# A change to a kernel

A Trainium2 kernel in Tile. Each change is traced through the code before it is run; then its result is given, and at the end why.

## The inputs

The reference program's inputs, by name, type and shape:

~~~text
L0_attn_a_x: float32 [8, 512, 256]
L0_attn_a_W_q: float32 [256, 256]
L0_attn_a_W_k: float32 [256, 256]
L0_attn_a_W_v: float32 [256, 256]
L0_attn_b_q_w: float32 [16, 64, 256]
L0_attn_b_q_b: float32 [16, 1, 64]
L0_attn_b_k_w: float32 [16, 64, 256]
L0_attn_b_k_b: float32 [16, 1, 64]
L0_attn_b_v_w: float32 [16, 64, 256]
L0_attn_b_v_b: float32 [16, 1, 64]
L0_attn_b_l_w: float32 [256, 1024]
L0_attn_b_l_b: float32 [1, 256]
L0_ffn_W_r: float32 [256, 256]
L0_ffn_W_k: float32 [256, 256]
L0_ffn_W_v: float32 [256, 256]
L0_ffn_mu_r: float32 [256]
L0_ffn_mu_k: float32 [256]
~~~

## The kernel

This version passes the check below.

~~~python
from contextlib import ExitStack
import concourse.bass as bass
import concourse.tile as tile
from concourse import mybir
from concourse._compat import with_exitstack
from concourse.masks import make_identity
F32 = mybir.dt.float32
AF = mybir.ActivationFunctionType
ALU = mybir.AluOpType
AX = mybir.AxisListType
P = 128
B, S, D = 8, 512, 256
H, HD = 16, 64
NT = S // P
KC = D // P
NP = H // 2
HS = S // 2
LN_EPS = 1e-5
NORM_EPS = 1e-12
BANK = 1.72
FFN = 1.1 + 6 * BANK
FAST = BANK / 2
BANKS = 4
X_LANDS = 12.0
PASS = {"T": 0.3, "A": 0.1, "V": 0.1, "G": 0.1}
class Steps:
    def __init__(self, gen, due, lead):
        self.gen, self.due, self.rank = gen, due, due - lead
        self.advance(None)
    def advance(self, end):
        try:
            step = self.gen.send(end)
        except StopIteration:
            self.live = False
            return
        self.live = True
        self.on, self.cost, self.ready = step[:3]
        self.gate = step[3] if len(step) > 3 else -1
        self.mark = step[4] if len(step) > 4 else None
class Order:
    def __init__(self):
        self.free = {"T": 0.0, "A": 0.0, "V": 0.0, "G": 0.0}
        self.chains, self.period, self.spent = [], -1, 0.0
        self.marks = {None: 0.0}
        self.banks, self.current = [], None
    @property
    def now(self):
        return self.free["T"]
    def add(self, gen, due, lead=0):
        self.chains.append(Steps(gen, due, lead))
    def place(self, on, us, ready):
        self.free[on] = max(self.free[on], ready) + us
        return self.free[on] + PASS[on]
    def take(self):
        while not self.vacant():
            self.run(self.banks[-BANKS])
        self.banks.append(self.current)
    def give(self):
        self.banks = [None if c is self.current else c for c in self.banks]
    def vacant(self):
        return len(self.banks) < BANKS or self.banks[-BANKS] is None
    def start(self, c):
        return max(c.ready, self.free[c.on], self.marks[c.mark])
    def run(self, c):
        if c.on == "T":
            self.spent += c.cost
        end = self.place(c.on, c.cost, max(c.ready, self.marks[c.mark]))
        outer, self.current = self.current, c
        c.advance(end)
        self.current = outer
        if not c.live:
            self.chains.remove(c)
    def able(self, most=99.0):
        return [
            c for c in self.chains
            if c.mark in self.marks and c.gate <= self.period
            and (c.on != "T" or c.cost <= most and self.vacant())
        ]
    def first(self, a):
        c = min(a, key=self.start)
        same = [d for d in a if d.on == c.on and self.start(d) <= self.start(c) + 0.4]
        return min(same, key=lambda d: (d not in self.banks, d.rank))
    def fill(self, budget=0.0, slack=1.0):
        begin = self.spent
        late = {"V": slack, "A": slack, "G": slack + 2.0}
        while True:
            a = [
                c for c in self.able(2 * (budget - (self.spent - begin)))
                if (self.start(c) <= self.now + 0.2 if c.on == "T"
                    else self.start(c) + c.cost <= self.now + late[c.on])
            ]
            if not a:
                return
            self.run(self.first(a))
    def until(self, period):
        while any(c.due <= period for c in self.chains):
            self.run(self.first(self.able()))
    def finish(self):
        self.period = 10**6
        while self.chains:
            self.run(self.first(self.able()))
@with_exitstack
def kernel_body(ctx: ExitStack, tc: tile.TileContext, a: dict, out: bass.AP):
    nc = tc.nc
    const = ctx.enter_context(tc.tile_pool(name="const", bufs=1))
    res = ctx.enter_context(tc.tile_pool(name="res", bufs=4))
    one = ctx.enter_context(tc.tile_pool(name="one", bufs=1))
    two = ctx.enter_context(tc.tile_pool(name="two", bufs=2))
    small = ctx.enter_context(tc.tile_pool(name="small", bufs=8))
    epool = ctx.enter_context(tc.tile_pool(name="epool", bufs=6))
    cpool = ctx.enter_context(tc.tile_pool(name="cpool", bufs=6))
    heads = ctx.enter_context(tc.tile_pool(name="heads", bufs=3))
    parts = ctx.enter_context(tc.tile_pool(name="parts", bufs=2))
    ps_sc = ctx.enter_context(tc.tile_pool(name="ps_sc", bufs=2, space=bass.MemoryType.PSUM))
    ps_mm = ctx.enter_context(tc.tile_pool(name="ps_mm", bufs=BANKS, space=bass.MemoryType.PSUM))
    ctx.enter_context(tc.manual_schedule())
    order = Order()
    x, asked = {}, {}
    def load_x(b, queues=None):
        x[b] = res.tile([P, NT, D], F32, tag="x", name=f"x_{b}")
        asked[b] = order.now
        rows = a["x"][b].rearrange("(t p) d -> p t d", p=P)
        if queues is None:
            nc.sync.dma_start(out=x[b], in_=rows)
        else:
            for t in range(NT):
                queues[t % len(queues)].dma_start(out=x[b][:, t, :], in_=rows[:, t, :])
            asked[b] -= X_LANDS
    def weight(name, shape, queue):
        t = const.tile(shape, F32, tag=name, name=name)
        queue.dma_start(out=t, in_=a[name])
        return t
    load_x(0, [nc.sync, nc.scalar])
    wkv = const.tile([P, KC, 2 * D], F32, tag="wkv", name="wkv")
    for kc in range(KC):
        (nc.sync, nc.scalar)[kc].dma_start(out=wkv[:, kc, :], in_=a["wkv"][:, kc, :])
    load_x(1)
    wq = weight("wq", [P, KC, D], nc.scalar)
    mu = weight("mu", [P, 2, KC], nc.gpsimd)
    fk = weight("fk", [P, KC, D], nc.sync)
    fr = weight("fr", [P, KC, D], nc.scalar)
    fv = weight("fv", [P, KC, D], nc.sync)
    ident = const.tile([P, P], F32, tag="ident", name="ident")
    make_identity(nc, ident)
    neg_half = const.tile([P, 4], F32, tag="neg_half", name="neg_half")
    nc.gpsimd.memset(neg_half, -0.5)
    mean_s = const.tile([P, P], F32, tag="mean_s", name="mean_s")
    nc.gpsimd.memset(mean_s, 1.0 / S)
    bias = const.tile([P, 2, NP], F32, tag="bias", name="bias")
    nc.gpsimd.dma_start(out=bias[:, 0, :], in_=a["qb"])
    nc.gpsimd.dma_start(out=bias[:, 1, :], in_=a["kb"])
    aq = weight("aq", [P, KC, H * HD], nc.sync)
    ak = weight("ak", [P, KC, H * HD], nc.scalar)
    av = weight("av", [P, KC, H * HD], nc.sync)
    vb = const.tile([P, H * HD], F32, tag="vb", name="vb")
    lb = const.tile([P, 1, D], F32, tag="lb", name="lb")
    dbias = const.tile([P, 2, NP // 2], F32, tag="dbias", name="dbias")
    dvb = const.tile([P, 2, 2 * P], F32, tag="dvb", name="dvb")
    nc.gpsimd.dma_start(out=vb, in_=a["vb"].partition_broadcast(P))
    nc.gpsimd.dma_start(out=lb[:, 0, :], in_=a["lb"].partition_broadcast(P))
    def bank(name):
        order.take()
        return ps_mm.tile([P, 512], F32, tag="mm", name=name)
    sets = {}
    def buffers(own):
        if own not in sets:
            s = {
                n: one.tile([P, 2, 512], F32, tag=f"{n}{own}", name=f"{n}{own}")
                for n in ("xn", "xr", "xk")
            }
            s["ka"], s["r"] = s["xn"], s["xk"]
            s["xp"] = one.tile([P, 2, KC, HS + 1], F32, tag=f"xp{own}", name=f"xp{own}")
            nc.gpsimd.memset(s["xp"][:, 0, :, 0:1], 0.0)
            sets[own] = s
        return sets[own]
    def chunks(t, h):
        return t[:, h, :].rearrange("p (k s) -> p k s", k=KC)
    def tiles(t, h):
        return t[:, h, :].rearrange("p (t d) -> p t d", t=2)
    def normed_t(src, name, s, h, dst, ready, gate=-1):
        ready = yield "V", 1.15, ready
        mv = small.tile([P, 2, 2], F32, tag="mv", name=f"mv_{name}_{h}")
        for u in range(2):
            st = small.tile([P, 6], F32, tag="st", name=f"st_{name}_{h}_{u}")
            nc.vector.bn_stats(st, src[:, 2 * h + u, :])
            nc.vector.bn_aggr(mv[:, u, :], st)
        ready = yield "G", 0.95, ready
        rstd = small.tile([P, 2], F32, tag="rstd", name=f"rstd_{name}_{h}")
        nc.gpsimd.tensor_scalar(rstd, mv[:, :, 1], LN_EPS, 1.0, ALU.add, ALU.mult)
        nc.gpsimd.tensor_tensor(rstd, rstd, neg_half[:, :2], ALU.pow)
        ready = yield "V", 0.72, ready
        xn = tiles(s["xn"], h)
        for u in range(2):
            nc.vector.tensor_scalar(
                xn[:, u, :], src[:, 2 * h + u, :], mv[:, u, 0:1], rstd[:, u : u + 1],
                ALU.subtract, ALU.mult,
            )
        ready = yield "T", 0.55, ready, gate
        ps = bank(f"tr_{name}_{h}").rearrange("p (k s) -> p k s", k=KC)
        for kc in range(KC):
            for u in range(2):
                nc.tensor.transpose(
                    ps[:, kc, u * P : (u + 1) * P], xn[:, u, kc * P : (kc + 1) * P], ident
                )
        ready = yield "A", 0.65, ready
        to = dst()
        if h == 0 and to is None:
            nc.scalar.copy(s["xp"][:, 1, :, 0:1], ps[:, :, HS - 1 : HS])
        if to is None:
            to = s["xp"][:, h, :, 1:]
        nc.scalar.copy(to, ps)
        order.give()
        order.marks[name, h] = ready
        return ready
    def rows(name, lhs, rhs):
        ps = bank(name)
        n = len(lhs)
        for u in range(2):
            for i in range(n):
                nc.tensor.matmul(
                    ps[:, u * D : (u + 1) * D],
                    lhsT=lhs[i][:, u * P : (u + 1) * P],
                    rhs=rhs[i],
                    start=(i == 0),
                    stop=(i == n - 1),
                )
        return ps
    def chunks_of(w):
        return [w[:, kc, :] for kc in range(KC)]
    def half_of(xb, h):
        return xb[:, 2 * h : 2 * h + 2, :].rearrange("p t d -> p (t d)")
    def ffn(xb, name, s, h, ready, add_on):
        ready = yield from normed_t(xb, name, s, h, lambda: None, ready)
        ready = yield "G", 1.05, ready, -1, (name, 0)
        xp = s["xp"][:, h]
        xr, xk = chunks(s["xr"], h), chunks(s["xk"], h)
        nc.gpsimd.tensor_tensor(xr, xp[:, :, 1:], xp[:, :, :HS], ALU.subtract)
        for i, dst in ((1, xk), (0, xr)):
            ready = yield "V", 0.84, ready
            for kc in range(KC):
                nc.vector.scalar_tensor_tensor(
                    dst[:, kc, :], xr[:, kc, :], mu[:, i, kc : kc + 1], xp[:, kc, :HS],
                    ALU.mult, ALU.add,
                )
            if i == 1:
                mixed = ready
        done = yield "T", BANK, mixed
        ps = bank(f"k_{name}_{h}")
        for dc in range(KC):
            for kc in range(KC):
                nc.tensor.matmul(
                    ps[:, dc * HS : (dc + 1) * HS], lhsT=fk[:, kc, dc * P : (dc + 1) * P],
                    rhs=xk[:, kc, :], start=(kc == 0), stop=(kc == KC - 1),
                )
        done = yield "A", 0.6, done
        ka, r = s["ka"][:, h, :], s["r"][:, h, :]
        nc.scalar.activation(ka, ps, AF.Relu)
        squared = yield "V", 0.7, done
        nc.vector.scalar_tensor_tensor(ka, ps, 0.5, ka, ALU.mult, ALU.mult)
        order.give()
        ready = yield "T", BANK, ready
        ps = rows(f"r_{name}_{h}", chunks_of(xr), chunks_of(fr))
        yield "A", 0.6, ready
        nc.scalar.activation(r, ps, AF.Tanh, scale=0.5)
        order.give()
        ready = yield "T", BANK, squared
        ps = rows(f"o_{name}_{h}", chunks_of(chunks(s["ka"], h)), chunks_of(fv))
        ready = yield "V", 0.7, ready
        nc.vector.scalar_tensor_tensor(r, r, 1.0, ps, ALU.add, ALU.mult)
        order.give()
        return (yield from add_to(xb, h, r, ready, add_on))
    def add_to(xb, h, r, ready, add_on):
        ready = yield *(("V", 0.7) if add_on is nc.vector else ("G", 1.3)), ready
        xt = half_of(xb, h)
        add_on.tensor_tensor(xt, xt, r, ALU.add)
        return ready
    xta, vh, fronts = {}, {}, set()
    halves, means = {}, {}
    def both(key):
        halves[key] = halves.get(key, 0) + 1
        return halves[key] == 2
    def add_front(b):
        if b < B and (b < 2 or b - 1 in fronts) and b in x:
            for h in range(2):
                order.add(linear(b, h), *due_of(b))
    def due_of(b):
        return (-1 if b == 0 else NP * b - 4), NP
    def adder(b):
        return nc.vector if b < 2 else nc.gpsimd
    def power(dst, src, b, h, i, ready):
        ready = yield "G", 0.95, ready
        nc.gpsimd.tensor_scalar(dst, src, NORM_EPS**2, 1.0, ALU.max, ALU.mult)
        nc.gpsimd.tensor_tensor(dst, dst, neg_half[:, :2], ALU.pow)
        return ready
    def linear(b, h):
        xb, s = x[b], buffers(b == 1)
        ready = yield from normed_t(
            xb, f"a{b}", s, h, lambda: s["xp"][:, h, :, 1:], asked[b] + X_LANDS
        )
        xt, kv = s["xp"][:, h, :, 1:], tiles(s["ka"], h)
        ss = small.tile([P, 2], F32, tag="ss", name=f"ssk_{b}_{h}")
        arrived = ready
        for u in range(2):
            ready = yield "T", BANK, arrived
            ps = bank(f"kv_{b}_{h}_{u}")
            for kc in range(KC):
                nc.tensor.matmul(
                    ps, lhsT=xt[:, kc, u * P : (u + 1) * P], rhs=wkv[:, kc, :],
                    start=(kc == 0), stop=(kc == KC - 1),
                )
            ready = yield "A", 0.96, ready
            vs = two.tile([P, D], F32, tag="av", name=f"av_{b}_{h}_{u}")
            nc.scalar.copy(vs, ps[:, D:])
            sq = one.tile([P, D], F32, tag="sq", name=f"sqk_{b}_{h}_{u}")
            nc.scalar.activation(sq, ps[:, :D], AF.Square, accum_out=ss[:, u : u + 1])
            if u == 1:
                order.add(queries(b, h), *due_of(b))
            ready = yield "V", 0.42, ready
            nc.vector.tensor_mul(kv[:, u, :], ps[:, :D], vs)
            order.give()
        rn = small.tile([P, 2], F32, tag="rn", name=f"rnk_{b}_{h}")
        ready = yield from power(rn, ss, b, h, 0, ready)
        for u in range(2):
            ready = yield "V", 0.45, ready
            if b not in means:
                means[b] = kv[:, u, :]
                nc.vector.tensor_scalar(means[b], kv[:, u, :], rn[:, u : u + 1], None, ALU.mult)
            else:
                nc.vector.scalar_tensor_tensor(
                    means[b], kv[:, u, :], rn[:, u : u + 1], means[b], ALU.mult, ALU.add
                )
        if both(f"a{b}"):
            order.add(mean(b, ready), *due_of(b))
    def queries(b, h):
        s = buffers(b == 1)
        xt = s["xp"][:, h, :, 1:]
        ready = yield "T", BANK, order.marks[f"a{b}", h]
        ps = rows(f"q_{b}_{h}", chunks_of(xt), chunks_of(wq))
        ready = yield "A", 1.8, ready
        ss = small.tile([P, 2], F32, tag="ss", name=f"ssq_{b}_{h}")
        for u in range(2):
            sq = one.tile([P, D], F32, tag="sq", name=f"sqq_{b}_{h}_{u}")
            nc.scalar.activation(
                sq, ps[:, u * D : (u + 1) * D], AF.Square, accum_out=ss[:, u : u + 1]
            )
        nc.scalar.copy(s["r"][:, h, :], ps)
        order.give()
        rn = small.tile([P, 2], F32, tag="rnq", name=f"rnq_{b}_{h}")
        ready = yield from power(rn, ss, b, h, 1, ready)
        halves[b, h] = rn
        order.marks["q", b, h] = ready
    def mean(b, ready):
        ready = yield "T", 0.43, ready
        ps = bank(f"gf_{b}")
        nc.tensor.matmul(ps[:, :D], lhsT=mean_s, rhs=means[b], start=True, stop=True)
        ready = yield "A", 0.4, ready
        gf = one.tile([P, D], F32, tag="gf", name=f"gf_{b}")
        nc.scalar.copy(gf, ps[:, :D])
        order.give()
        for h in range(2):
            order.add(front(b, h, gf, ready), *due_of(b))
    def front(b, h, gf, ready):
        xb, s = x[b], buffers(b == 1)
        ready = yield "V", 0.84, ready, -1, ("q", b, h)
        rn, qs = halves[b, h], tiles(s["r"], h)
        for u in range(2):
            nc.vector.scalar_tensor_tensor(
                qs[:, u, :], qs[:, u, :], rn[:, u : u + 1], gf, ALU.mult, ALU.mult
            )
        ready = yield from add_to(xb, h, s["r"][:, h, :], ready, adder(b))
        ready = yield from ffn(xb, f"f{b}", s, h, ready, adder(b))
        def to():
            if b not in xta:
                xta[b] = two.tile([P, KC, S], F32, tag="xta", name=f"xta_{b}")
            return xta[b][:, :, h * HS : (h + 1) * HS]
        ready = yield from normed_t(xb, f"n{b}", s, h, to, ready, NP * (b - 1) - 3)
        if not both(f"f{b}"):
            if b == 0:
                order.add(values(0, 0), 0)
        else:
            if b:
                order.add(sums_of_rows(b, ready), NP * b - 3)
            fronts.add(b)
            if b:
                add_front(b + 1)
        yield "G", 1.3, ready
        xh = xb[:, 2 * h : 2 * h + 2, :]
        nc.gpsimd.tensor_tensor(xh, xh, lb.to_broadcast([P, 2, D]), ALU.add)
    xts, blocks = {}, {}
    def sums_of_weights(w, tag, split):
        s = const.tile([P, 3, H * HD // 2], F32, tag=tag, name=tag)
        blocks[tag] = s
        v = [split(w[:, kc, :]) for kc in range(KC)]
        (a11, a21), (a12, a22) = v
        s1, s2, s4 = (s[:, i, :].rearrange("p (g c) -> p g c", g=a11.shape[1]) for i in range(3))
        for dst, x0, x1, op in (
            (s1, a21, a22, ALU.add), (s2, s1, a11, ALU.subtract), (s4, a12, s2, ALU.subtract),
            (a21, a11, a21, ALU.subtract),
        ):
            ready = yield "G", 1.3, 0.0
            nc.gpsimd.tensor_tensor(dst, x0, x1, op)
        order.marks[tag] = ready
    def sums_of_rows(b, ready):
        (b11, b12), (b21, b22) = (
            (xta[b][:, kc, :HS], xta[b][:, kc, HS:]) for kc in range(KC)
        )
        for i in range(4):
            ready = yield "G", 0.7, ready, NP * (b - 1) + 5
            if i == 0:
                t = xts[b] = one.tile([P, 3, HS], F32, tag="xts", name=f"xts_{b}")
            dst, x0, x1 = (
                (t[:, 1, :], b22, b12), (b12, b12, b11), (t[:, 0, :], b22, b12),
                (t[:, 2, :], b21, t[:, 0, :]),
            )[i]
            nc.gpsimd.tensor_tensor(dst, x0, x1, ALU.subtract)
        order.marks["xts", b] = ready
    def blocks_of_rows(b):
        t = xts[b]
        return [
            xta[b][:, 0, :HS], xta[b][:, 1, :HS], xta[b][:, 1, HS:], t[:, 2, :],
            xta[b][:, 0, HS:], t[:, 0, :], t[:, 1, :],
        ]
    def blocks_of_weights(w, sums, split, g):
        n = split(w[:, 0, :])[0].shape[2]
        (a11, s3), (a12, a22) = (
            [v[:, g, :] for v in split(w[:, kc, :])] for kc in range(KC)
        )
        s1, s2, s4 = (sums[:, i, g * n : (g + 1) * n] for i in range(3))
        return [a11, a12, s4, a22, s1, s2, s3]
    def seven(name, mul, c, begin, join):
        (c11, c12), (c21, c22) = c
        def product(n):
            ready = yield "T", FAST, 0.0
            ps = bank(f"m{n}_{name}")
            mul(ps, n - 1)
            return ps.rearrange("p (u s) -> p u s", u=2), ready
        ps, ready = yield from product(1)
        u1 = yield from begin(ps, c11, ready)
        ps, ready = yield from product(6)
        u2 = yield "V", 0.7, max(ready, u1)
        nc.vector.tensor_tensor(c12, ps, c11, ALU.add)
        order.give()
        ps, ready = yield from product(2)
        p2 = yield "A", 0.6, ready
        a2 = parts.tile([P, 2, HS], F32, tag="part", name=f"part_{name}")
        nc.scalar.copy(a2, ps)
        order.give()
        ps, ready = yield from product(7)
        u3 = yield from join(ps, c21, c12, max(ready, u2))
        ps, ready = yield from product(5)
        ready = yield "A", 0.6, ready
        nc.scalar.copy(c22, ps)
        order.give()
        u4 = yield "G", 1.3, max(ready, u3)
        nc.gpsimd.tensor_tensor(c12, c12, c22, ALU.add)
        u7 = yield "G", 1.3, u4
        nc.gpsimd.tensor_tensor(c22, c22, c21, ALU.add)
        ps, ready = yield from product(3)
        yield "V", 0.7, max(ready, u4)
        nc.vector.tensor_tensor(c12, ps, c12, ALU.add)
        order.give()
        ps, ready = yield from product(4)
        yield "V", 0.7, max(ready, u7)
        nc.vector.tensor_tensor(c21, ps, c21, ALU.add)
        order.give()
        yield "G", 1.3, p2
        nc.gpsimd.tensor_tensor(c11, c11, a2, ALU.add)
    def split_pairs(w):
        v = w.rearrange("p (g i c) -> p g i c", i=2, c=P)
        return v[:, :, 0, :], v[:, :, 1, :]
    def split_values(w):
        v = w.rearrange("p (g i c) -> p g i c", i=2, c=2 * P)
        return v[:, :, 0, :], v[:, :, 1, :]
    def project_pairs(g):
        b, p = divmod(g, NP)
        lhs = [
            blocks_of_weights(w, blocks[tag], split_pairs, p // 2)
            for w, tag in ((aq, "sums_q"), (ak, "sums_k"))
        ]
        rhs = blocks_of_rows(b)
        for i in range(2):
            qk[g + i] = heads.tile([P, 2, S], F32, tag="qk", name=f"qk_{g + i}")
        def mul(ps, n):
            for w in range(2):
                nc.tensor.matmul(
                    ps[:, w * HS : (w + 1) * HS], lhsT=lhs[w][n], rhs=rhs[n],
                    start=True, stop=True,
                )
        def begin(ps, dst, ready):
            ready = yield "A", 0.82, ready
            for w in range(2):
                nc.scalar.activation(
                    dst[:, w, :], ps[:, w, :], AF.Identity, bias=bias[:, w, p : p + 1]
                )
            order.give()
            return ready
        def join(ps, dst, part, ready):
            ready = yield "V", 0.84, ready
            for w in range(2):
                nc.vector.scalar_tensor_tensor(
                    dst[:, w, :], ps[:, w, :], dbias[:, w, p // 2 : p // 2 + 1], part[:, w, :],
                    ALU.add, ALU.add,
                )
            order.give()
            return ready
        c = [[qk[g + i][:, :, j * HS : (j + 1) * HS] for j in range(2)] for i in range(2)]
        yield from seven(f"qk_{g}", mul, c, begin, join)
    def values_fast(b, half):
        rhs = blocks_of_weights(av, blocks["sums_v"], split_values, half)
        lhs = blocks_of_rows(b)
        v = vh[b, half] = one.tile([P, NT, 512], F32, tag=f"v{half}", name=f"v_{b}_{half}")
        def mul(ps, n):
            for u in range(2):
                nc.tensor.matmul(
                    ps[:, u * HS : (u + 1) * HS], lhsT=lhs[n][:, u * P : (u + 1) * P],
                    rhs=rhs[n], start=True, stop=True,
                )
        def spread(row):
            return row.unsqueeze(1).to_broadcast([P, 2, 256])
        def begin(ps, dst, ready):
            ready = yield "V", 0.7, ready
            nc.vector.tensor_tensor(
                dst, ps, spread(vb[:, half * 512 : half * 512 + 256]), ALU.add
            )
            order.give()
            return ready
        def join(ps, dst, part, ready):
            ready = yield "V", 0.7, ready
            nc.vector.tensor_tensor(dst, ps, spread(dvb[:, half, :]), ALU.add)
            order.give()
            ready = yield "G", 1.3, ready
            nc.gpsimd.tensor_tensor(dst, dst, part, ALU.add)
            return ready
        c = [
            [v[:, 2 * j : 2 * j + 2, i * 256 : (i + 1) * 256] for j in range(2)] for i in range(2)
        ]
        yield from seven(f"v_{b}_{half}", mul, c, begin, join)
    def values(b, half):
        cols = slice(half * 512, half * 512 + 512)
        for t in range(NT):
            done = yield "T", BANK, 0.0, -1, (f"n{b}", t // 2)
            if t == 0:
                vh[b, half] = one.tile([P, NT, 512], F32, tag=f"v{half}", name=f"v_{b}_{half}")
            ps = bank(f"v_{b}_{half}_{t}")
            for kc in range(KC):
                nc.tensor.matmul(
                    ps, lhsT=xta[b][:, kc, t * P : (t + 1) * P], rhs=av[:, kc, cols],
                    start=(kc == 0), stop=(kc == KC - 1),
                )
            if t == NT - 1:
                order.add(sums_of_rows(b, done), 0)
            yield "V", 0.7, done
            nc.vector.tensor_tensor(vh[b, half][:, t, :], ps, vb[:, cols], ALU.add)
            order.give()
        for w, tag, split in (
            (aq, "sums_q", split_pairs), (ak, "sums_k", split_pairs), (av, "sums_v", split_values)
        ):
            order.add(sums_of_weights(w, tag, split), 2 if w is av else 1)
    ctxt = {}
    def project_out(b, half):
        pairs = range(half * NP // 2, (half + 1) * NP // 2)
        lead = 2 * NP * (b == B - 1)
        for tp in range(NT // 2):
            ready = yield "T", 2 * BANK, 0.0, NP * b + 4 + 4 * half
            ps = rows(
                f"y_{b}_{half}_{tp}",
                [ctxt[b, p][:, tp * HS : (tp + 1) * HS] for p in pairs],
                [al[:, p, :] for p in pairs],
            )
            ready = yield "V", 0.7, ready
            xt = half_of(x[b], tp)
            nc.vector.tensor_tensor(xt, ps, xt, ALU.add)
            order.give()
            if half == 1:
                order.add(tail(b, tp, ready), NP * (b + 2) + 1, lead)
        if half == 0:
            order.add(project_out(b, 1), NP * b + 10, lead)
    def tail(b, h, ready):
        last = b == B - 1
        add_on = nc.vector if last else nc.gpsimd
        yield from ffn(x[b], f"g{b}", buffers(not last), h, ready, add_on)
        ts = slice(2 * h, 2 * h + 2)
        rows_out = out[b].rearrange("(t p) d -> p t d", p=P)
        nc.sync.dma_start(out=rows_out[:, ts, :], in_=x[b][:, ts, :])
        if both(f"g{b}") and b + 4 < B:
            load_x(b + 4)
            add_front(b + 4)
    qk, es, sums, vsc = {}, {}, {}, {}
    def project(g, which):
        b, p = divmod(g, NP)
        w = (aq, ak)[which]
        if g not in qk:
            qk[g] = heads.tile([P, 2, S], F32, tag="qk", name=f"qk_{g}")
        dst = qk[g][:, which, :]
        ps = bank(f"qk_{g}_{which}")
        for kc in range(KC):
            nc.tensor.matmul(
                ps, lhsT=w[:, kc, p * P : (p + 1) * P], rhs=xta[b][:, kc, :],
                start=(kc == 0), stop=(kc == KC - 1),
            )
        at = bias[:, which, p : p + 1]
        if which == 1:
            nc.vector.tensor_scalar(dst, ps, at, None, ALU.add)
        else:
            nc.scalar.activation(dst, ps, AF.Identity, bias=at)
        order.place("AV"[which], 0.75, order.place("T", BANK, 0.0))
    def scores(g, c):
        qt, kt = qk[g][:, 0, :], qk[g][:, 1, :]
        if c == 0:
            sums[g] = small.tile([P, NT, 2], F32, tag="sums", name=f"sums_{g}")
        ps = ps_sc.tile([P, 2, S], F32, tag="sc", name=f"sc_{g}_{c}")
        for m in range(2):
            keys = slice(c * P + m * HD, c * P + (m + 1) * HD)
            for j in range(2):
                hs = slice(j * HD, (j + 1) * HD)
                nc.tensor.matmul(
                    ps[m * HD : (m + 1) * HD, j, :], lhsT=kt[hs, keys], rhs=qt[hs, :],
                    start=True, stop=True,
                )
        nm = small.tile([P, 2], F32, tag="nm", name=f"nm_{g}_{c}")
        nc.vector.tensor_reduce(nm, ps, AX.X, ALU.max, negate=True)
        e = epool.tile([P, 2, S], F32, tag="e", name=f"e_{g}_{c}")
        for j in range(2):
            nc.scalar.activation(
                e[:, j, :], ps[:, j, :], AF.Exp, bias=nm[:, j : j + 1],
                accum_out=sums[g][:, c, j : j + 1],
            )
        es[g, c] = e
        return order.place("A", 1.36, order.place("V", 1.22, order.place("T", 0.86, 0.0)))
    def scale_v(g, ready):
        b, p = divmod(g, NP)
        ready = yield "V", 0.2, ready
        rs = small.tile([P, NT, 2], F32, tag="rs", name=f"rs_{g}")
        nc.vector.reciprocal(rs, sums[g])
        yield "G", 1.05, ready
        vs = vsc[g] = two.tile([P, NT, 2, HD], F32, tag="vs", name=f"vs_{g}")
        cols = slice((p % 4) * P, (p % 4 + 1) * P)
        nc.gpsimd.tensor_tensor(
            vs,
            vh[b, p // 4][:, :, cols].rearrange("p t (j d) -> p t j d", j=2),
            rs.unsqueeze(3).to_broadcast([P, NT, 2, HD]),
            ALU.mult,
        )
    def context(g):
        cx = [bank(f"cx_{g}_{m}") for m in range(2)]
        for c in range(NT):
            for m in range(2):
                ks = slice(m * HD, (m + 1) * HD)
                for j in range(2):
                    nc.tensor.matmul(
                        cx[m][j * HD : (j + 1) * HD, :], lhsT=vsc[g][ks, c, j, :],
                        rhs=es[g, c][ks, j, :], start=(c == 0), stop=(c == NT - 1),
                    )
        b, p = divmod(g, NP)
        ct = cpool.tile([P, S], F32, tag="ctx", name=f"ctx_{g}")
        nc.scalar.copy(ct, cx[0])
        nc.vector.tensor_tensor(ct, cx[1], ct, ALU.add)
        ctxt[b, p] = ct
        order.place("V", 0.7, order.place("A", 0.6, order.place("T", 3.43, 0.0)))
    G = B * NP
    add_front(0)
    add_front(1)
    order.until(-1)
    al = weight("al", [P, NP, D], nc.sync)
    load_x(2)
    load_x(3)
    add_front(2)
    nc.vector.tensor_scalar(bias[:, 0, :], bias[:, 0, :], HD**-0.5, None, ALU.mult)
    halves_of = bias.rearrange("p w (g i) -> p w g i", i=2)
    nc.vector.tensor_tensor(dbias, halves_of[:, :, :, 1], halves_of[:, :, :, 0], ALU.subtract)
    halves_of = vb.rearrange("p (g i c) -> p g i c", i=2, c=2 * P)
    nc.gpsimd.tensor_tensor(dvb, halves_of[:, :, 1, :], halves_of[:, :, 0, :], ALU.subtract)
    for kc in range(KC):
        nc.scalar.mul(aq[:, kc, :], aq[:, kc, :], HD**-0.5)
    order.place("A", 2.0, 0.0)
    for g in range(2):
        project(g, 0)
        project(g, 1)
    def fast(g):
        b, at = divmod(g + 2, NP)
        if g == 1:
            order.add(project_pairs(2), g)
        elif at % 2 == 0 and g > 0 and b < B:
            order.add(project_pairs(g + 2), g)
        elif g % NP == 3:
            order.add(values_fast(g // NP, 1), g)
        elif g % NP == 7 and g < G - 1:
            order.add(values_fast(g // NP + 1, 0), g)
    total = B * (2.2 + 6 * BANK + 42 * FAST + 0.43 + 8 * BANK + 2 * FFN) - 4 * BANK - 2 * FFN
    total -= 6 * FAST
    for g in range(G + 1):
        order.period = g
        if g % NP == 4 and g < G:
            order.add(project_out(g // NP, 0), g + 2)
        if g < G:
            scores(g, 0)
            scores(g, 1)
            order.fill(3.4, 6.0) if g == 0 else order.fill(0, 4.0)
        if g > 0:
            context(g - 1)
            order.fill()
        if g < G:
            scores(g, 2)
            ready = scores(g, 3)
            order.fill(0, 3.0)
            share = (total - order.spent) / (G - g)
            begin = order.spent
            order.add(scale_v(g, ready), g)
            fast(g)
            order.until(g)
            if g < G - 1:
                order.fill(share - (order.spent - begin))
            else:
                order.fill(order.free["G"] - order.now, 4.0)
    order.finish()
def kernel(**inputs):
    import numpy as np
    import concourse.bacc as bacc
    from concourse.bass_utils import run_bass_kernel_spmd
    i = {k: np.asarray(v) for k, v in inputs.items()}
    def chunks(w):
        return np.ascontiguousarray(w.reshape(-1, P, w.shape[1]).transpose(1, 0, 2))
    def per_row(v):
        return np.ascontiguousarray(v.reshape(-1, P).T)
    A, F, T = "L0_attn_a_", "L0_ffn_", "L0_attn_b_"
    heads = {k: i[T + k + "_w"].reshape(H * HD, D).T for k in "qkv"}
    arrays = {
        "x": np.ascontiguousarray(i[A + "x"]),
        "wkv": chunks(np.concatenate([i[A + "W_k"].T, i[A + "W_v"].T], axis=1)),
        "wq": chunks(i[A + "W_q"].T),
        "fr": chunks(i[F + "W_r"].T),
        "fk": chunks(i[F + "W_k"].T),
        "fv": chunks(i[F + "W_v"].T),
        "mu": np.ascontiguousarray(
            np.stack([per_row(i[F + "mu_r"]), per_row(i[F + "mu_k"])], axis=1)
        ),
        "aq": chunks(heads["q"]),
        "ak": chunks(heads["k"]),
        "av": chunks(heads["v"]),
        "qb": per_row(i[T + "q_b"]),
        "kb": per_row(i[T + "k_b"]),
        "vb": np.ascontiguousarray(i[T + "v_b"].reshape(-1)),
        "al": chunks(i[T + "l_w"].T),
        "lb": np.ascontiguousarray(i[T + "l_b"].reshape(-1)),
    }
    nc = bacc.Bacc("TRN2", target_bir_lowering=False, num_devices=1)
    args = {
        k: nc.dram_tensor(f"in_{k}", v.shape, mybir.dt.from_np(v.dtype), kind="ExternalInput").ap()
        for k, v in arrays.items()
    }
    out = nc.dram_tensor("out_0", (B, S, D), F32, kind="ExternalOutput").ap()
    with tile.TileContext(nc) as tc:
        kernel_body(tc, args, out)
    r = run_bass_kernel_spmd(nc, [{f"in_{k}": v for k, v in arrays.items()}], core_ids=[0])
    return r.results[0]["out_0"]
~~~

## The check

Each version is built for the chip and then run in the instruction-level simulator with its race detector on. The run must end, and the outputs must be finite and agree with the reference within bounds. A version can fail by a data race, a semaphore race, a deadlock, NaN or inf, wrong values, a read of memory that it has not written, or a refusal by the build. The simulator fills memory that was never written with NaN and refuses most reads of bytes that still belong to an earlier tile. Tile gives a tile its slot at its first write; tiles of one tag take their slots in the order in which the code first writes them, while other ready work may be reordered; a deadlock over slots is found when the kernel is built. The race detector takes semaphore waits and drains, with what follows from them, as order. Queue order serves between TensorE's matmuls and transposes, except in the row-tile case below; on another engine it does not order a compute instruction's write after an earlier compute instruction's read, whatever the distance. It also counts as data races, when nothing orders them, two engines on one PSUM bank and 32-partition quadrant, reads included; two matmuls from different row tiles of one tiling mode into one bank and quadrant; and two Pool instructions in which different Q7 cores both read or both write the same 16 partitions, the cores being counted from each operand's start partition. A wait on an engine's compute instruction covers its earlier compute instructions. Most reads of SBUF or PSUM bytes last written under another tensor's name are refused, padding included.

## Change 1, to the kernel above

~~~diff
--- before.py
+++ after.py
@@ -427,10 +427,10 @@
         )
         s1, s2, s4 = (sums[:, i, g * n : (g + 1) * n] for i in range(3))
         return [a11, a12, s4, a22, s1, s2, s3]
-    def seven(name, mul, c, begin, join):
+    def seven(name, sums, mul, c, begin, join):
         (c11, c12), (c21, c22) = c
         def product(n):
-            ready = yield "T", FAST, 0.0
+            ready = yield "T", FAST, 0.0, -1, sums[n > 1]
             ps = bank(f"m{n}_{name}")
             mul(ps, n - 1)
             return ps.rearrange("p (u s) -> p u s", u=2), ready
@@ -463,8 +463,9 @@
         yield "V", 0.7, max(ready, u7)
         nc.vector.tensor_tensor(c21, ps, c21, ALU.add)
         order.give()
-        yield "G", 1.3, p2
+        ready = yield "G", 1.3, p2
         nc.gpsimd.tensor_tensor(c11, c11, a2, ALU.add)
+        order.marks[name] = ready
     def split_pairs(w):
         v = w.rearrange("p (g i c) -> p g i c", i=2, c=P)
         return v[:, :, 0, :], v[:, :, 1, :]
@@ -477,13 +478,12 @@
             blocks_of_weights(w, blocks[tag], split_pairs, p // 2)
             for w, tag in ((aq, "sums_q"), (ak, "sums_k"))
         ]
-        rhs = blocks_of_rows(b)
         for i in range(2):
             qk[g + i] = heads.tile([P, 2, S], F32, tag="qk", name=f"qk_{g + i}")
         def mul(ps, n):
             for w in range(2):
                 nc.tensor.matmul(
-                    ps[:, w * HS : (w + 1) * HS], lhsT=lhs[w][n], rhs=rhs[n],
+                    ps[:, w * HS : (w + 1) * HS], lhsT=lhs[w][n], rhs=blocks_of_rows(b)[n],
                     start=True, stop=True,
                 )
         def begin(ps, dst, ready):
@@ -504,15 +504,14 @@
             order.give()
             return ready
         c = [[qk[g + i][:, :, j * HS : (j + 1) * HS] for j in range(2)] for i in range(2)]
-        yield from seven(f"qk_{g}", mul, c, begin, join)
+        yield from seven(f"qk_{g}", ("sums_k", ("xts", b)), mul, c, begin, join)
     def values_fast(b, half):
         rhs = blocks_of_weights(av, blocks["sums_v"], split_values, half)
-        lhs = blocks_of_rows(b)
         v = vh[b, half] = one.tile([P, NT, 512], F32, tag=f"v{half}", name=f"v_{b}_{half}")
         def mul(ps, n):
             for u in range(2):
                 nc.tensor.matmul(
-                    ps[:, u * HS : (u + 1) * HS], lhsT=lhs[n][:, u * P : (u + 1) * P],
+                    ps[:, u * HS : (u + 1) * HS], lhsT=blocks_of_rows(b)[n][:, u * P : (u + 1) * P],
                     rhs=rhs[n], start=True, stop=True,
                 )
         def spread(row):
@@ -534,7 +533,7 @@
         c = [
             [v[:, 2 * j : 2 * j + 2, i * 256 : (i + 1) * 256] for j in range(2)] for i in range(2)
         ]
-        yield from seven(f"v_{b}_{half}", mul, c, begin, join)
+        yield from seven(f"v_{b}_{half}", ("sums_v", ("xts", b)), mul, c, begin, join)
     def values(b, half):
         cols = slice(half * 512, half * 512 + 512)
         for t in range(NT):
@@ -549,9 +548,10 @@
                 )
             if t == NT - 1:
                 order.add(sums_of_rows(b, done), 0)
-            yield "V", 0.7, done
+            ready = yield "V", 0.7, done
             nc.vector.tensor_tensor(vh[b, half][:, t, :], ps, vb[:, cols], ALU.add)
             order.give()
+        order.marks[f"v_{b}_{half}"] = ready
         for w, tag, split in (
             (aq, "sums_q", split_pairs), (ak, "sums_k", split_pairs), (av, "sums_v", split_values)
         ):
@@ -632,7 +632,7 @@
         ready = yield "V", 0.2, ready
         rs = small.tile([P, NT, 2], F32, tag="rs", name=f"rs_{g}")
         nc.vector.reciprocal(rs, sums[g])
-        yield "G", 1.05, ready
+        yield "G", 1.05, ready, -1, f"v_{b}_{p // 4}"
         vs = vsc[g] = two.tile([P, NT, 2, HD], F32, tag="vs", name=f"vs_{g}")
         cols = slice((p % 4) * P, (p % 4 + 1) * P)
         nc.gpsimd.tensor_tensor(
@@ -678,14 +678,13 @@
         project(g, 1)
     def fast(g):
         b, at = divmod(g + 2, NP)
-        if g == 1:
-            order.add(project_pairs(2), g)
-        elif at % 2 == 0 and g > 0 and b < B:
-            order.add(project_pairs(g + 2), g)
-        elif g % NP == 3:
-            order.add(values_fast(g // NP, 1), g)
-        elif g % NP == 7 and g < G - 1:
-            order.add(values_fast(g // NP + 1, 0), g)
+        if at % 2 == 0 and b < B and g >= 0:
+            order.add(project_pairs(g + 2), g + 1)
+        b, at = divmod(g, NP)
+        if at == 2:
+            order.add(values_fast(b, 1), g + 2)
+        elif at == 6 and b < B - 1:
+            order.add(values_fast(b + 1, 0), g + 2)
     total = B * (2.2 + 6 * BANK + 42 * FAST + 0.43 + 8 * BANK + 2 * FFN) - 4 * BANK - 2 * FFN
     total -= 6 * FAST
     for g in range(G + 1):
~~~

### Trace

**Step 1. Hunks in order.**
- `seven` takes `sums`. Each product is marked `sums[n > 1]`, so index 0 serves n = 1 and index 1 serves n = 2..7.
- The end of `seven` sets `order.marks[name]`.
- `project_pairs` and `values_fast` call `blocks_of_rows(b)` inside `mul`, so `xts[b]` is looked up late. `blocks[tag]` is still looked up at the add.
- `values` sets mark `v_0_0`, and the G step of `scale_v` waits on `v_{b}_{p//4}`.
- `fast` adds pairs at every even g with due g+1 (before: due g, and pair 2 at g = 1). `values_fast(b, 1)` moves from period 8b+3 to 8b+2, and `values_fast(b+1, 0)` from 8b+7 to 8b+6, both with due g+2.
- Tags touched through timing: `qk` (3 slots), `part` (2), `v0`/`v1` (1), `xts` (1), `xta` (2), `mm` (4 banks). No shapes change.

**Step 2. Is the mark "sums_k" enough for n = 1, which also reads aq?** `sums_of_weights` for q, k and v are added in that order, each step with ready 0.0. Starts on G are therefore equal, ranks are 1, 1, 2, and `min` keeps list order, so q's four steps are emitted before k's. Product 1 precedes the others in the chain, so n > 1 inherits sums_k and adds `("xts", b)`. Closed by `yield "G", 1.3, 0.0`.

**Step 3. Can n = 1 find no `xts[b]`?** For b = 0, `sums_of_rows(0)` is added before the weight sums with rank 0. Eight G steps of 1.3 precede the sums_k mark, about 10 us, while the four 0.7 steps become startable well before. For b ≥ 1 the row sums have due 8b-3, and the first user is added at 8b-2. This closes.

**Step 4. Does `blocks["sums_q"]` exist at g = 0?** `fast(0)` now calls `project_pairs(2)`, whose first advance reads `blocks[tag]`. The key is set when `values(0, 0)` adds the weight sums, after its fourth V step. `order.until(0)` comes after `fast(0)`, so only `until(-1)` and `fill(3.4, 6.0)` can finish `values`. The later `fill(0, 3.0)` admits no T step. The 3.4 budget covers two BANK products, yet batch 1 chains have rank 4-8 = -4 against 0 for `values`. The outcome depends on where batch 1 stands; a missing key would be a Python error. This stays open as a possibility.

**Step 5. `qk` slots.** At g = 2, scores(2, 3) is already emitted. qk_4 takes qk_1's slot, and qk_5 takes qk_2's, whose last read is emitted. Running on into period 3 disturbs only these; scores(4) follows `until(3)`. The last pair, 62, is added at g = 60. Closed.

**Step 6. `v0`, `v1`, `part`.** v1 of batch b is written from period 8b+2; its old tile was last read by `scale_v(8b-1)`, due 8b-1. v0 of batch b+1 is written from 8b+6; its old reader is `scale_v(8b+3)`. scale_v(8b+4) needs `v_b_1`, due 8b+4; scale_v(8b+8) needs `v_{b+1}_0`, due 8b+8. Names match `f"v_{b}_{half}"`. At most two `seven` chains are open at once: pair 4 (due 3) and values (due 4), then values and pair 6. `part` holds two. Closed.

**Step 7. `xts`, one slot: are all readers of xts_b emitted before xts_{b+1} is first written?** The writer is `ready = yield "G", 0.7, ready, NP * (b - 1) + 5`, which for batch b+1 opens at period 8b+5. The last reader of xts_b is `project_pairs(8b + 6)`, added at g = 8b+4. Before, its due was 8b+4, so `until(8b+4)` emitted product 4 before the gate opened. Now its due is 8b+5, so `until(8b+4)` no longer ends it. The gate line is untouched. The new marks order readers of xts_b after its writer; none orders the writer of xts_{b+1} after those readers.

**Step 8. Does the chain really run over?** Take b = 0, period 4. Pair 6 is added after scores(4, 3). What remains of the period is about 85.7/8 = 10.7 us of filled TensorE time. The chain needs 7 × 0.86 = 6.0 of that, emitted one step at a time. The A step of product 1 stands behind the four 1.36 us exponentials. V steps of 0.84 must fit `now + 1.0` after a 0.3 pass. Product 3 is emitted only after two G steps of 1.3, and product 4 only after product 3's V step, which starts after u4. That sums to roughly 12 us, without rank 8b+4 chains of batch b+2 going first. An overrun is likely in one of seven batches, though the arithmetic is rough.

**Step 9. What follows in period 8b+5?** After scores(5, 0) and scores(5, 1), `order.fill(0, 4.0)` admits no T step but admits G steps ending by now + 6. The row sums of batch 1 are available, since `due_of(1)` is 4. So xts_1 is first written in code order before product 4 of pair 6 reads `t[:, 2, :]` of xts_0. The one slot frees only after that later matmul. Pool stops at this write, and later Pool work stands behind it: u4 and u7 if unemitted, `scale_v(5)`, layer-norm `rstd`. Any TensorE instruction placed before product 4 that needs one of those closes a cycle. If product 4 alone is left and comes next, TensorE might still pass.

**Step 10. Same question for `xta`, two slots.** xta_{b+2} is written after gate `NP * (b - 1) - 3`, which for b+2 is also 8b+5. Pair 8b+6 reads xta_b in products 1, 2, 3 and 5. Front b+2 has rank 8b+4, so its gated transposes go ahead of the pair, rank 8b+5. A second place with the same overrun.

**Step 11. Operands and banks.** Matmul operands, PSUM tiles and engines are unchanged, and `order.take` still bounds open banks to four. No new illegal operand or space.

**Step 12. Weighing.** The strongest fault is the slot cycle of steps 7 to 10: two gates were set by pairs ending in period 8b+4, and the new due is 8b+5. It rests on an estimated overrun. The key lookup of step 4 is second and less certain. Stale values are unlikely, since Tile holds a slot until its readers end. The forecast is a deadlock over slots found at the build, with a pass if every pair finishes early.

Verdict before the run: it deadlocks (chance of passing: 36 in 100).

### Result

The version deadlocked.

~~~text
DeadlockException: Deadlock detected!
Tile xts_1_1259 (needed by I-1260, InstTensorTensor from kernel.py::415) is waiting for a slot of tag 'xts' of pool 'one' (bufs=1); all of that tag's slots are held by xts_0_585.
If the tiles on a line above must be live at the same time, raise bufs= for their tag or give some of them another tag.
  line 751, in kernel: with tile.TileContext(nc) as tc:
~~~

## Trying a fix

Steps 7 and 9 found this fault. xts_1_1259 and I-1260 at line 415 are the batch 1 row sums, and xts_0_585 is batch 0's, still awaited by pair 6. Step 10's xta gate has the same slip, so both are mended.

~~~diff
--- before.py
+++ after.py
@@ -374,5 +374,5 @@
                 xta[b] = two.tile([P, KC, S], F32, tag="xta", name=f"xta_{b}")
             return xta[b][:, :, h * HS : (h + 1) * HS]
-        ready = yield from normed_t(xb, f"n{b}", s, h, to, ready, NP * (b - 1) - 3)
+        ready = yield from normed_t(xb, f"n{b}", s, h, to, ready, NP * (b - 1) - 2)
         if not both(f"f{b}"):
             if b == 0:
@@ -405,6 +405,7 @@
             (xta[b][:, kc, :HS], xta[b][:, kc, HS:]) for kc in range(KC)
         )
+        free = f"qk_{NP * b - 2}" if b else None
         for i in range(4):
-            ready = yield "G", 0.7, ready, NP * (b - 1) + 5
+            ready = yield "G", 0.7, ready, NP * (b - 1) + 5, free
             if i == 0:
                 t = xts[b] = one.tile([P, 3, HS], F32, tag="xts", name=f"xts_{b}")
~~~

The mark `qk_{NP * b - 2}` is set after the previous batch's last pair has emitted every product. Pair and row sums are both due in period 8b-3, so `until` finishes both and `xts[b]` exists before its users are added. The xta gate opens one period later, after that pair's due. Shifted work could expose another slot cycle; the counts for `qk`, `part` and `v0`/`v1` still hold, so a pass is more likely. Chance of passing: 80 in 100.

The patched version passed the check.

The run confirms that the patched version builds and passes; it was not run on a chip. The patch cures the fault: the mark holds back the emission of the row sums, not just a report of the checker. It gives up starting them before the last pair's final Pool add, and `xta` transposes in period 8b+5. No run tested the `xta` hunk alone, so its need is unproven. The message names the slot's holder; pair 6 as its reader comes from the code.

## Why change 1 failed

The rule that decides is that a tile gets its slot at its first write, in code order, and with one slot that write waits for every reader of the earlier tile. Its first half, the slot at the first write in code order, comes from the check's text. Before the change the last pair of a batch was due in period 8b+4, so `until` emitted all its products before the gate of the next row sums opened at 8b+5. A reader emitted after that write deadlocks when it waits, directly or through earlier TensorE work, on Pool work behind the write; the message does not name that link.

On a chip. The build stops while the instructions are being ordered, so no program exists and nothing reaches a chip.

The trace in hindsight. Step 7 decided it, and step 9 followed it to the slot.

Step 4 is false where "only `until(-1)` and `fill(3.4, 6.0)` can finish `values`": its last step is on V, which `fill(0, 3.0)` admits.

Step 8's "about 85.7/8 = 10.7 us" leaves out the deductions: `total` is 685.4 - 34.9 = 650.5, or 10.2 per period before the prologue's spending. The overrun was an estimate; the result fits it.

The exception leaves the `with tile.TileContext(nc) as tc:` line, after emission, so step 4's missing-key doubt is settled.

The `xta` overrun of step 10 is not named by the message; the patched version moves that gate to 8b+6, but no run shows that it was needed.

To carry over. When a change lets a chain of readers end one period later, check every gate that lets the tile that takes the same slot be first written. Confirm that it, or a mark beside it, opens only after the last reader is emitted, or that no reader still to be emitted waits on that write or on work behind it.
